# A change to a kernel

A Trainium2 kernel in raw Bass. Each change is traced through the code before it is run; then its result is given, and at the end why.

## The inputs

From the reference program:

~~~python
kernel_name = 'mk_conv_attn_hybrid_d2_conv_nchw128_r4_58730a'
~~~

The reference program's inputs, by name, type and shape:

~~~text
x: float32 [8, 32, 16, 16]
L0_conv_w_dw: float32 [16, 1, 5, 5]
L0_conv_ln_w: float32 [16]
L0_conv_w_off: float32 [3, 16]
L0_conv_wq: float32 [32, 32]
L0_conv_wk: float32 [32, 32]
L0_conv_wv: float32 [32, 32]
L0_conv_wo: float32 [32, 32]
L0_conv_rpe: float32 [4, 31, 31]
L1_ffn_gate_w: float32 [16, 32]
L1_ffn_gate_b: float32 [16]
L1_ffn_weight1: float32 [16, 33, 128]
L1_ffn_weight2: float32 [16, 129, 32]
~~~

## The kernel

This version passes the check below. Parts that the changes do not touch are left out, as marked.

~~~python
from contextlib import ExitStack
import numpy as np
import concourse.bass as bass
from concourse import mybir
F32 = mybir.dt.float32
BF16 = mybir.dt.bfloat16
U32 = mybir.dt.uint32
ALU = mybir.AluOpType
ACT = mybir.ActivationFunctionType
AX = mybir.AxisListType
P = 128
B, C = 8, 32
IMG = 16
M = IMG * IMG
NHALF = M // P
G = 2
# ... lines 17 to 19 left out
KS, STRIDE, PAD = 5, 4, 2
# ... lines 21 to 27 left out
NE, HID = 16, 128
E4 = P // C
EQ = NE // E4
TOPK = 8
NT = 2
B4 = B // NT
# ... lines 34 to 41 stand in the diff
SCORE_BOUND = float(C)
TAKEN = -3e38
SQRT_SET, LN_EXP_SET, GELU_SET = 3, 6, 10
SHUT = 2.0 ** 40
# ... lines 46 to 51 left out
CONST_COLS, NCONST = columns(
    ("same_b", B), ("eps", 1), ("bound", 1), ("head", HG), ("ref_x", 1), ("at_row", 4), ("at_pixel", 3),
    ("points", 2 * N),
    ("ident", P), ("center", P), ("avg", P),
    ("same_b4", NT * B), ("minus_b4", B4), ("row_b", B), ("row_slot", E4), ("frac_x", IMG), ("steps", MAXSHIFT),
    ("shut", P), ("center_c", P))
CONST_CUTS = (0, CONST_COLS["ident"][0], CONST_COLS["same_b4"][0], CONST_COLS["shut"][0], NCONST)
# ... lines 59 to 100 left out
def build(nc, x_in, consts_in, weights_in, w1_in, w2_in, out):
    with ExitStack() as ctx:
        def sb(name, shape, dt=F32):
            return ctx.enter_context(nc.sbuf_tensor(name, shape, dt))
        def sem(name):
            return ctx.enter_context(nc.semaphore(name))
        ps = ctx.enter_context(nc.psum_tensor("ps", [P, 8 * 512], F32))
        def bank(n, cols=512):
            return ps[:, 512 * n:512 * n + cols]
# ... lines 110 to 114 left out
        def const(name):
            lo, hi = CONST_COLS[name]
            return cst[:, lo:hi]
# ... lines 118 to 120 left out
        ident, same_b = const("ident"), const("same_b")
# ... lines 122 to 132 left out
        gate_blk = sb("gate_blk", [P, NT, NE, B])
# ... lines 134 to 155 left out
        vo = sb("vo", [P, G, NT, B4 * C])
# ... lines 157 to 179 left out
        d_prob = sb("d_prob", [P, NHALF, 32, N])
        prob_t = sb("prob_t", [P, NHALF, G, NT, P])
        x_nat = sb("x_nat", [P, NT, M])
        wo_sum = sb("wo_sum", [P, G])
# ... lines 184 to 207 stand in the diff
        g_sum = sb("g_sum", [P, 1])
        g_rec = sb("g_rec", [P, 1])
        chosen = sb("chosen", [P, M])
        top = sb("top", [P, TOPK])
        rest = sb("rest", [P, M])
        rec_row = sb("rec_row", [C, P])
        row_rec = sb("row_rec", [P, B])
        picked_t = sb("picked_t", [P, NHALF, P])
        pooled = sb("pooled", [P, EQ, E4, B])
        hidden_blk = sb("hidden_blk", [P, EQ, E4, E4, B])
        out2_blk = sb("out2_blk", [P, B, C])
        y_sb = sb("y_sb", [P, NT, M])
        xnt_ps = bank(0).rearrange("p (h g c) -> p h g c", h=NHALF, g=G)
# ... lines 221 to 243 stand in the diff
        lg_ps = ps[:, 3072:4096].rearrange("p (h g t k j) -> p h g t k j", h=NHALF, g=G, t=NT, k=HG)
        hid_ps = bank(3, P).rearrange("p (q e b) -> p q e b", q=EQ, e=E4)
        first_banks, second_banks = [(2, 3), (4, 5)], (6, 7)
        late_ps = ps[:, 1024:3072].rearrange("p (b h q) -> p b h q", b=B4, h=NHALF)
        def banks(pair, cols):
            return ps[:, 512 * pair[0]:512 * pair[0] + 1024].rearrange("p (b q) -> p b q", b=2)[:, :, 0:cols]
# ... lines 250 to 261 left out
        xn_turned, xn_tok_copied, x_nat_loaded = sem("xn_turned"), sem("xn_tok_copied"), sem("x_nat_loaded")
# ... lines 263 to 274 left out
        vo_done, vo_copied = sem("vo_done"), sem("vo_copied")
# ... lines 276 to 280 left out
        d_exp_ready, d_rec_ready = sem("d_exp_ready"), sem("d_rec_ready")
        d_prob_ready = [sem(f"d_prob_ready{h}") for h in range(NHALF)]
        prob_turned, prob_copied, att_done = sem("prob_turned"), sem("prob_copied"), sem("att_done")
        ln_c_ready, ln_sq_ready, ln_ss_ready, ln_log_ready, ln_rstd_ready = (
# ... lines 285 to 297 stand in the diff
        pooled_done, pooled_ready, hidden_done = sem("pooled_done"), sem("pooled_ready"), sem("hidden_done")
        hidden_ready = sem("hidden_ready")
        out2_done, out2_ready = sem("out2_done"), sem("out2_ready")
        y_done, y_ready = sem("y_done"), sem("y_ready")
        def conv_view(g, i):
            rows = qpad_ps[g][:, STRIDE * i:STRIDE * i + KS, :]
            return bass.AP(tensor=rows.tensor, offset=rows.offset,
                           ap=[list(rows.ap[0]), [STRIDE, NK], [PADIMG, KS], [1, KS]])
# ... lines 306 to 310 left out
        def tap(engine, product, g, window, shift, weights, x0=0):
            return engine.tensor_tensor(
                product[:, g, :, :, x0:], window[:, :, x0 + shift:IMG + shift].rearrange("p (y h) x -> p h y x", h=HG),
                weights[:, g, x0:].unsqueeze(1).unsqueeze(1).to_broadcast([P, HG, IMG, IMG - x0]), ALU.mult)
        def centred_ps(h):
            return att_ps[h].rearrange("p (b c) -> p b c", b=B)
# ... lines 317 to 327 stand in the diff
                cols = slice(CONST_CUTS[n], CONST_CUTS[n + 1])
                sp.dma_start(cst[:, cols], consts_in[:, cols]).then_inc(const_loaded[n], 16)
            sp.dma_start(x_sb[:, 0, :], x_in[0]).then_inc(x_loaded[0], 16)
            load_const(0)
# ... lines 332 to 336 left out
            for t in range(NT):
                for b in range(B4):
                    sp.dma_start(x_nat[C * b:C * b + C, t, :],
                                 x_in[:, GC * (B4 * t + b):GC * (B4 * t + b) + GC, :]).then_inc(x_nat_loaded, 16)
            sp.wait_ge(y_ready, 1)
            sp.dma_start(out[0], y_sb[:, 0, :]).then_inc(stored, 16)
            sp.wait_ge(stored, 32)
        @block.gpsimd
        def _(pool):
            steps = [0]
            def link(ins):
                steps[0] += 1
# ... lines 349 to 354 stand in the diff
            def blocks(dst, src, n_groups, width):
                return nc.gpsimd.tensor_tensor(
                    dst, src.unsqueeze(2).to_broadcast([P, n_groups, B, width]),
                    same_b.unsqueeze(1).unsqueeze(3).to_broadcast([P, n_groups, B, width]), ALU.mult)
# ... lines 359 to 363 left out
            same_b4 = const("same_b4").rearrange("p (t b) -> p t b", t=NT)
            rpe = weight("rpe").rearrange("p (g k) -> p g k", g=G)
            nc.gpsimd.tensor_tensor(
                rpe_blk[:, :, :, :], rpe.unsqueeze(2).to_broadcast([P, G, 4, HG * RPAD]),
                const("minus_b4").unsqueeze(1).unsqueeze(3).to_broadcast([P, G, 4, HG * RPAD]),
                ALU.mult).then_inc(rpe_blk_ready, 1)
            link(nc.gpsimd.tensor_scalar(wk_s[:, :, :], wkvo[:, 0], QK_SCALE, None, ALU.mult))
# ... lines 371 to 374 left out
            nc.gpsimd.tensor_copy(back_to_n[:, :].rearrange("p (r x) -> p x r", x=NK),
                                  ident.rearrange("p (x r) -> p x r", x=NK)).then_inc(back_to_n_ready, 1)
            pool.wait_ge(off_n_ready, 1)
            for g in range(G):
                blocks(woblk[:, g].unsqueeze(1), wkvo[:, 2, g].unsqueeze(1), 1, C).then_inc(wkvo_ready, 1)
            nc.gpsimd.tensor_tensor(
                gate_blk[:, :, :, :], weight("gate_w").unsqueeze(1).unsqueeze(3).to_broadcast([P, NT, NE, B]),
                same_b4.unsqueeze(2).to_broadcast([P, NT, NE, B]), ALU.mult).then_inc(gate_blk_ready, 1)
# ... lines 383 to 388 left out
            nc.gpsimd.tensor_tensor(odd[:, :], odd_over[:, :], over[:, :, 2], ALU.add).then_inc(masks_ready, 1)
# ... lines 390 to 392 left out
            link(nc.gpsimd.tensor_tensor(dist[:, :, :], frac[:, :].unsqueeze(2).to_broadcast([P, G, IMG]),
                                         const("frac_x").unsqueeze(1).to_broadcast([P, G, IMG]), ALU.subtract))
            nc.gpsimd.tensor_scalar(tap_next[:, :, :], dist[:, :, :], 0.0, None, ALU.max)
            link(nc.gpsimd.tensor_scalar(tap_prev[:, :, :], dist[:, :, :], -1.0, 0.0, ALU.mult, ALU.max))
            pool.wait_ge(hat_smp_ready, 1)
            for h in range(NHALF):
                nc.gpsimd.tensor_tensor(w_smp[:, h], hat_smp[:, h], hat_smp[:, 2], ALU.mult).then_inc(w_smp_ready, 1)
            link(nc.gpsimd.tensor_tensor(tap_both[:, :, :], tap_next[:, :, :], tap_prev[:, :, :], ALU.add))
            nc.gpsimd.tensor_scalar(tap_here[:, :, :], tap_both[:, :, :], -1.0, 1.0, ALU.mult,
                                    ALU.add).then_inc(taps_ready, 1)
# ... lines 403 to 405 left out
            tap(nc.gpsimd, right, 0, win, 1, tap_next).then_inc(part_ready[0], 1)
            tap(nc.gpsimd, here, 0, win, 0, tap_here).then_inc(part_ready[0], 1)
            pool.wait_ge(wo_c_ready, 1)
            for g in range(G):
# ... lines 410 to 436 stand in the diff
            act.dma_start(wts[:, 0:WEIGHT_CUT], weights_in[:, 0:WEIGHT_CUT]).then_inc(weights_loaded[0], 16)
            def load_table(functions):
                nc.scalar.add_instruction(mybir.InstLoadActFuncSet(
# ... lines 440 to 444 left out
            nc.scalar.activation(gn_std[:, :], meanvar[:, :, 1], ACT.Sqrt, bias=const("eps")).then_inc(gn_std_ready, 1)
            def copy_q(g):
                act.wait_ge(off_ready, g + 1)
                nc.scalar.activation(q_sb[:, g].rearrange("p (y x) -> p y x", y=IMG), q_ps[g],
                                     ACT.Copy).then_inc(q_copied, 1)
            act.wait_ge(xn_turned, 1)
            nc.scalar.activation(xn_tok[:, :, :, :], xnt_ps, ACT.Copy, scale=0.5).then_inc(xn_tok_copied, 1)
            copy_q(0)
            act.wait_ge(centered, 1)
            nc.scalar.activation(off_sq[:, :], cen_ps, ACT.Square).then_inc(squared, 1)
            act.wait_ge(var_done, 1)
            nc.scalar.activation(off_std[:, :], var_ps, ACT.Sqrt, bias=const("eps")).then_inc(off_std_ready, 1)
# ... lines 457 to 465 left out
            def distance(a, k, axis, place):
                act.wait_ge(points_ready, axis + 1)
                return nc.scalar.activation(a[:, k], points[:, axis], ACT.Abs, bias=const(place)[:, k:k + 1],
                                            scale=-1.0)
# ... lines 470 to 474 left out
            nc.scalar.activation(hat_smp[:, :, :], a_smp[:, :, :], ACT.Relu, bias=1.0, scale=-1.0).then_inc(
                hat_smp_ready, 1)
            act.wait_ge(off_done, 4)
            nc.scalar.activation(half_tanh[:, :], off_ps[2], ACT.Tanh, scale=0.5).then_inc(half_tanh_ready, 1)
            load_table(LN_EXP_SET)
            act.wait_ge(shifts_done, 1)
            nc.scalar.activation(win[:, :, :], row_ps[0][:, :, 0:IMG + 1], ACT.Copy).then_inc(win_copied, 1)
            def copy_heads(w, ready):
                for hh in range(HG):
                    nc.scalar.activation(kv[:, w, :, :, hh], kv_ps[w].rearrange("p g (t j) -> p g t j", t=NT), ACT.Copy,
                                         scale=const("head")[:, hh:hh + 1]).then_inc(ready, 1)
# ... lines 486 to 488 left out
            nc.scalar.activation(d_exp[:, 0], d_sub[:, 0], ACT.Exp).then_inc(d_exp_ready, 1)
# ... lines 490 to 492 left out
            nc.scalar.activation(d_exp[:, 1], d_sub[:, 1], ACT.Exp).then_inc(d_exp_ready, 1)
            act.wait_ge(vo_done, 1)
            nc.scalar.activation(vo_c[:, :, :, :], voc_ps, ACT.Copy).then_inc(vo_copied, 1)
            for h in range(NHALF):
                act.wait_ge(prob_turned, h + 1)
# ... lines 498 to 508 stand in the diff
                                     scale=float(C) ** -0.5).then_inc(ln_sq_ready, 1)
            def keep_centred(h):
                nc.scalar.activation(ln_c[:, h], centred_ps(h), ACT.Copy).then_inc(ln_c_ready, 1)
            square_centred(0)
# ... lines 513 to 519 stand in the diff
            keep_centred(1)
            def exponent(dst, scores):
                return nc.scalar.activation(dst, scores, ACT.Exp, bias=const("bound"))
            for h in range(NHALF):
                act.wait_ge(scores_done, h + 1)
                exponent(e_tok[:, 0:2, h], banks(first_banks[h], M)).then_inc(exp_ready, 1)
            act.wait_ge(scores_done, 3)
            exponent(e_tok[:, 2:4].rearrange("p b h q -> p b (h q)"), banks(second_banks, 512)).then_inc(exp_ready, 1)
            act.wait_ge(scores_done, 4)
# ... lines 529 to 554 stand in the diff
            nc.scalar.activation(hidden_diagonal(), hid_ps, ACT.Gelu).then_inc(hidden_ready, 1)
            act.wait_ge(y_done, 2)
            nc.scalar.activation(y_sb[:, 1, :], y_ps[1], ACT.Copy).then_inc(act_step, 1)
            act.wait_ge(act_step, 1)
            act.dma_start(out[1], y_sb[:, 1, :]).then_inc(stored, 16)
        @block.tensor
        def _(pe):
            mm = nc.tensor.matmul
            def nx_rows(nx):
                return slice(nx * P // NK, (nx + 1) * P // NK)
            def keep_busy(wait, n_bank):
                for _ in range(BUSY[wait]):
                    mm(bank(n_bank, P), zeros[:, :], zeros[:, :], start=True, stop=True)
            pe.wait_ge(zeros_set, 1)
            keep_busy("xn_ready", 7)
# ... lines 570 to 584 left out
            mm(cen_ps, const("center"), off[:, :], start=True, stop=True).then_inc(centered, 1)
            pe.wait_ge(squared, 1)
            mm(var_ps, const("avg"), off_sq[:, :], start=True, stop=True).then_inc(var_done, 1)
# ... lines 588 to 662 left out
            pe.wait_ge(x_nat_loaded, 16 * B)
# ... lines 664 to 677 left out
            keep_busy("d_prob_ready", 0)
            for h in range(NHALF):
                pe.wait_ge(d_prob_ready[h], 1)
                for g in range(G):
                    for t in range(NT):
                        first = 2 * B * g + B * t
                        last = nc.tensor.transpose(
                            pt_ps[:, h, g, t], d_prob[:, h, first:first + B].rearrange("p b n -> p (b n)"), ident)
                last.then_inc(prob_turned, 1)
            keep_busy("prob_copied", 7)
            pe.wait_ge(vo_copied, 1)
            for h in range(NHALF):
                pe.wait_ge(prob_copied, h + 1)
                for t in range(NT):
                    for g in range(G):
                        last = mm(att_ps[h][:, P * t:P * t + P], prob_t[:, h, g, t], vo_c[:, g, t],
# ... lines 694 to 705 stand in the diff
                          stop=True, skip_group_check=True)
            def score_first(h):
                for b in range(2):
                    last = score(bank(first_banks[h][b], M), b, h)
                return last
            def score_second(h):
                for b in range(2, 4):
                    last = score(bank(second_banks[b - 2])[:, M * h:M * h + M], b, h, start=(h == 0))
# ... lines 714 to 810 stand in the diff
                          pooled[:, q].rearrange("p e b -> p (e b)"), start=False, stop=True,
                          skip_group_check=True)
# ... lines 813 to 819 stand in the diff
                    last = mm(out2_ps[E4 * B * q:E4 * B * q + E4 * B],
# ... lines 821 to 832 stand in the diff
            def link(ins):
                steps[0] += 1
                ins.then_inc(dve_step, 1)
                dve.wait_ge(dve_step, steps[0])
            tt = nc.vector.tensor_tensor
            ts = nc.vector.tensor_scalar
            stt = nc.vector.scalar_tensor_tensor
            reduce = nc.vector.tensor_reduce
            nc.vector.memset(zeros[:, :], 0.0).then_inc(zeros_set, 1)
            nc.vector.memset(ps[:, 1024:2048], 0.0).then_inc(qpad_zeroed, 1)
            for g in range(G):
                dve.wait_ge(x_loaded[g], 16)
                link(nc.vector.bn_stats(stats[:, g], x_sb[:, g]))
# ... lines 846 to 849 left out
            tt(wblk[:, 0, 0],
               wq[:, 0].rearrange("p (g o) -> p g o", g=G).unsqueeze(2).to_broadcast([P, G, B, GC]),
               same_b.unsqueeze(1).unsqueeze(3).to_broadcast([P, G, B, GC]), ALU.mult).then_inc(wq_ready, 1)
            dve.wait_ge(gn_std_ready, 1)
            link(nc.vector.reciprocal(gn_rstd[:, :], gn_std[:, :]))
            for g in range(G):
                ts(xn[:, g], x_sb[:, g], meanvar[:, g, 0:1], gn_rstd[:, g:g + 1], ALU.subtract,
                   ALU.mult).then_inc(xn_ready, 1)
            dw = weight("dw").rearrange("p (a b) -> p a b", a=KS).unsqueeze(1).to_broadcast([P, NK, KS, KS])
            for g in range(G):
# ... lines 860 to 863 left out
                reduce(off[:, g * N:(g + 1) * N], taps[:, g].rearrange("p i j k -> p (i j) k"), AX.X,
                       ALU.add).then_inc(off_ready, 1)
# ... lines 866 to 871 left out
            tt(off_nblk[:, :, :, :], off_wblk[:, :, :, :], off_rstd[:, :, :].unsqueeze(2).to_broadcast([P, G, B, N]),
               ALU.mult).then_inc(off_n_ready, 1)
            dve.wait_ge(weights_loaded[1], 16)
            link(reduce(wo_sum[:, :], wkvo[:, 2], AX.X, ALU.add))
            stt(out=wo_c[:, :, :], in0=wo_sum[:, :].unsqueeze(2).to_broadcast([P, G, C]), scalar=-1.0 / C,
                in1=wkvo[:, 2], op0=ALU.mult, op1=ALU.add).then_inc(wo_c_ready, 1)
            for axis in range(2):
                dve.wait_ge(tanh_ready, axis + 1)
                stt(out=points[:, axis].rearrange("p (q n) -> p q n", n=N),
                    in0=th[:, axis].rearrange("p (q n) -> p q n", n=N), scalar=OFFSET,
                    in1=const("points")[:, axis * N:(axis + 1) * N].unsqueeze(1).to_broadcast([P, G * B, N]),
                    op0=ALU.mult, op1=ALU.add).then_inc(points_ready, 1)
            for k in range(4):
                dve.wait_ge(a_rel_ready, k + 1)
                ts(minus_hat_rel[:, k], a_rel[:, k], -1.0, 0.0, ALU.add, ALU.min).then_inc(hat_rel_ready, 1)
# ... lines 887 to 900 left out
            stt(out=xs[:, :, :].rearrange("p g n -> p (g n)"), in0=half_tanh[:, :], scalar=1.0,
                in1=xs_ps.rearrange("p g n -> p (g n)"), op0=ALU.add, op1=ALU.mult).then_inc(xs_ready, 1)
# ... lines 903 to 910 left out
            for h in range(NHALF):
                dve.wait_ge(logits_done, h + 1)
                link(reduce(d_max[:, h], lg_rows[h], AX.X, ALU.max))
                tt(d_sub[:, h], lg_rows[h], d_max[:, h].unsqueeze(2).to_broadcast([P, 32, N]),
                   ALU.subtract).then_inc(d_sub_ready, 1)
            for h in range(NHALF):
                dve.wait_ge(d_exp_ready, h + 1)
                link(reduce(d_sum[:, h], d_exp[:, h], AX.X, ALU.add))
                if h == 0:
                    nc.vector.reciprocal(d_rec[:, h], d_sum[:, h]).then_inc(d_rec_ready, 1)
                else:
                    link(nc.vector.reciprocal(d_rec[:, h], d_sum[:, h]))
                    by_denominator(nc.vector, h).then_inc(d_prob_ready[h], 1)
            def by_token(a):
                return a.unsqueeze(2).to_broadcast([P, B, C])
# ... lines 926 to 932 stand in the diff
                tt(t1[:, h], centred_ps(h) if h else ln_c[:, h], by_token(ln_rstd[:, 0, h]),
# ... lines 934 to 964 stand in the diff
                tt(g_tok[:, h], raw_ps[:, h], ln_rstd[:, 1, h].unsqueeze(1).to_broadcast([P, NE, B]),
                   ALU.mult).then_inc(g_tok_ready, 1)
            dve.wait_ge(g_done, 1)
            link(nc.vector.max(top[:, :], g_ps[0]))
            ts(g_low[:, :], top[:, 0:1], -1.0, None, ALU.mult).then_inc(g_low_ready, 1)
            nc.vector.match_replace(rest[:, :], top[:, :], g_ps[0], TAKEN).then_inc(g_low_ready, 1)
            dve.wait_ge(g_low_ready, 2)
            dve.wait_ge(g_exp_ready, 1)
            for h in range(NHALF):
                tokens = slice(P * h, P * h + P)
                stt(out=chosen[:, tokens], in0=rest[:, tokens], scalar=0.5 * TAKEN, in1=g_exp[:, tokens],
                    op0=ALU.is_le, op1=ALU.mult).then_inc(chosen_ready, 1)
                if h == 0:
# ... lines 978 to 989 stand in the diff
                tt(pooled[C * e:C * e + C, :, e, :],
# ... lines 991 to 1003 stand in the diff
    from concourse.bass_utils import run_bass_kernel_spmd
    x_rows = np.ascontiguousarray(np.asarray(x).reshape(B, G, GC, M).transpose(1, 0, 2, 3).reshape(G, P, M))
    w = np.zeros((P, NWEIGHT), np.float32)
# ... lines 1007 to 1038 left out
~~~

## The check

Each version is built for the chip and then run in the instruction-level simulator with its race detector on. The run must end, and the outputs must be finite and agree with the reference within bounds. A version can fail by a data race, a semaphore race, a deadlock, NaN or inf, wrong values, a read of memory that it has not written, or a refusal by the build. The simulator fills memory that was never written with NaN and refuses most reads of bytes that still belong to an earlier tile.

## Change 1, to the kernel above

~~~diff
--- before.py
+++ after.py
@@ -34,8 +34,8 @@
 EPS = 1e-5
 BUSY = {
     "xn_ready": 45, "off_ready": 22, "off_blk_ready": 28, "w_smp_ready": 20, "xs_ready": 8,
-    "d_prob_ready": 0, "prob_copied": 3, "t1_ready": 20, "t1_copied": 7, "g_tok_ready": 8,
-    "chosen_ready": 14, "hidden_ready": 3, "out2_ready": 2,
+    "d_prob_ready": 0, "prob_copied": 3, "t1_ready": 2, "t1_second": 3, "g_low_ready": 8,
+    "chosen_ready": 8, "pooled_ready": 10, "hidden_ready": 3, "out2_ready": 4,
 }
 QK_SCALE = float(DH) ** -0.5
 OFFSET = 1.0 / NK * 0.5 * (IMG - 1)
@@ -184,24 +184,26 @@
         wo_c = sb("wo_c", [P, G, C])
         woblk_c = sb("woblk_c", [P, G, B, C])
         vo_c = sb("vo_c", [P, G, NT, B4 * C])
-        x2 = sb("x2", [P, NHALF, B, C])
         ln_c = sb("ln_c", [P, NHALF, B, C])
         u = sb("u", [P, NHALF, B, C])
         ln_sq = sb("ln_sq", [P, NHALF, B, C + 1])
-        ln_ss = sb("ln_ss", [P, 2, NHALF, B])
+        ln_ss = sb("ln_ss", [P, NHALF, B])
         ln_log = sb("ln_log", [P, 2, NHALF, B])
         ln_rstd = sb("ln_rstd", [P, 2, NHALF, B])
-        c_scaled = sb("c_scaled", [P, NHALF, B, C])
-        u_sq = sb("u_sq", [P, NHALF, B, C + 1])
+        ones = sb("ones", [P, C])
+        c_t = sb("c_t", [P, NT, M])
+        x_conv = sb("x_conv", [P, NT, M])
+        sum_c = sb("sum_c", [P, NT, M])
+        u_sq = sb("u_sq", [P, NT, M])
+        sum_sq = sb("sum_sq", [P, NT, M])
+        sum_log = sb("sum_log", [P, NT, M])
+        sum_rec = sb("sum_rec", [P, NT, M])
+        o_t = sb("o_t", [P, NT, M])
+        res_t = sb("res_t", [P, NT, M])
         t1 = sb("t1", [P, NHALF, B, C])
         t1_t = sb("t1_t", [P, NT, M])
         e_tok = sb("e_tok", [P, B, NHALF, M])
-        e_sum = sb("e_sum", [P, B, NHALF])
-        e_fold = sb("e_fold", [P, 2, 2, M // 2])
-        e_rec = sb("e_rec", [P, B, NHALF])
         ut = sb("ut", [P, NT, M])
-        o_n = sb("o_n", [P, NHALF, B, C])
-        t2 = sb("t2", [P, NHALF, B, C])
         g_tok = sb("g_tok", [P, NHALF, NE, B])
         g_low = sb("g_low", [P, 1])
         g_exp = sb("g_exp", [P, M])
@@ -221,23 +223,27 @@
         off_ps = [bank(n, G * B * N) for n in (0, 1, 4)]
         row_ps = [ps[:, 1024 * g:1024 * g + 1024].rearrange("p (r c) -> p r c", c=RPAD) for g in range(G)]
         pt_ps = ps[:, 0:1024].rearrange("p (h g t m) -> p h g t m", h=NHALF, g=G, t=NT)
-        t1t_ps = [bank(h, NT * P).rearrange("p (t m) -> p t m", t=NT) for h in range(NHALF)]
-        ot_ps = [bank(t, M) for t in range(NT)]
-        y_ps = [bank(t, M) for t in range(NT)]
+        t1t_ps = [bank(6 + h, NT * P).rearrange("p (t m) -> p t m", t=NT) for h in range(NHALF)]
+        conv_ps = bank(0).rearrange("p (t m) -> p t m", t=NT)
+        ct_ps = bank(1).rearrange("p (t m) -> p t m", t=NT)
+        sum_ps = [bank(n, M) for n in (1, 7)]
+        ot_ps = [bank(n, M) for n in (6, 0)]
+        ss_ps = ps[:, 5 * 512 + M:5 * 512 + M + NHALF * B].rearrange("p (h b) -> p h b", h=NHALF)
+        y_ps = [bank(n, M) for n in (1, 5)]
         qpad_ps = [bank(2 + g, PADIMG * PADIMG).rearrange("p (y x) -> p y x", y=PADIMG) for g in range(G)]
         q_ps = [qpad_ps[g][:, PAD:PAD + IMG, PAD:PAD + IMG] for g in range(G)]
         att_ps = [bank(2 + h, B * C) for h in range(NHALF)]
-        raw_ps = bank(6, NHALF * P).rearrange("p (h e b) -> p h e b", h=NHALF, e=NE)
-        g_ps = [bank(n, M) for n in (3, 7)]
+        raw_ps = bank(5, NHALF * P).rearrange("p (h e b) -> p h e b", h=NHALF, e=NE)
+        g_ps = [bank(n, M) for n in (3, 2)]
         xs_ps = bank(4, G * P).rearrange("p (g n) -> p g n", g=G)
         kv_ps = [bank(n, G * P).rearrange("p (g n) -> p g n", g=G) for n in (5, 4)]
         vo_ps = bank(5).rearrange("p (g t j) -> p g t j", g=G, t=NT)
         voc_ps = bank(4).rearrange("p (g t j) -> p g t j", g=G, t=NT)
-        u_ps = [bank(4 + t, NHALF * P).rearrange("p (h b c) -> p h b c", h=NHALF, b=B4) for t in range(NT)]
-        pickt_ps = [bank(n, P) for n in (4, 5)]
-        recrow_ps = bank(6, P)[0:C]
+        u_ps = bank(4).rearrange("p (t h b c) -> p t h b c", t=NT, h=NHALF, b=B4)
+        pickt_ps = [bank(n, P) for n in (4, 7)]
+        recrow_ps = bank(2, P)[0:C]
         out2_ps = bank(7, C)
-        pool_ps = bank(2, P)[0:C]
+        pool_ps = ps[0:C, 4 * 512 + M:4 * 512 + M + P]
         cen_ps = bank(6, G * N)
         var_ps = bank(7, G * N)
         tx_ps = ps[:, 7 * 512 + 64:7 * 512 + 64 + G]
@@ -285,13 +291,15 @@
             sem("ln_c_ready"), sem("ln_sq_ready"), sem("ln_ss_ready"), sem("ln_log_ready"), sem("ln_rstd_ready"))
         t1_ready, t1_turned = sem("t1_ready"), sem("t1_turned")
         t1_copied = [sem(f"t1_copied{h}") for h in range(NHALF)]
-        folded_ready = sem("folded_ready")
-        scores_done, exp_ready, e_sum_ready = sem("scores_done"), sem("exp_ready"), sem("e_sum_ready")
-        e_rec_ready = sem("e_rec_ready")
-        ut_done, ut_copied, u_turned, x2_ready = sem("ut_done"), sem("ut_copied"), sem("u_turned"), sem("x2_ready")
-        u_copied, raw_done, g_tok_ready, u_sum_ready = sem("u_copied"), sem("raw_done"), sem("g_tok_ready"), sem("u_sum_ready")
-        t2_ready, g_done = sem("t2_ready"), sem("g_done")
-        c_scaled_ready = [sem(f"c_scaled_ready{t}") for t in range(NT)]
+        ones_set, c_turned, c_copied = sem("ones_set"), sem("c_turned"), sem("c_copied")
+        conv_done, x_conv_ready = sem("conv_done"), sem("x_conv_ready")
+        scores_done, exp_ready = sem("scores_done"), sem("exp_ready")
+        sums_done, sum_c_ready, ot_done, ut_ready = sem("sums_done"), sem("sum_c_ready"), sem("ot_done"), sem("ut_ready")
+        sum_sq_ready, u_sq_ready, ss_done = sem("sum_sq_ready"), sem("u_sq_ready"), sem("ss_done")
+        sum_log_ready, sum_rec_ready = sem("sum_log_ready"), sem("sum_rec_ready")
+        o_t_ready, res_ready = sem("o_t_ready"), sem("res_ready")
+        u_turned, u_copied, raw_done, g_tok_ready = sem("u_turned"), sem("u_copied"), sem("raw_done"), sem("g_tok_ready")
+        g_done = sem("g_done")
         g_low_ready, g_exp_ready = sem("g_low_ready"), sem("g_exp_ready")
         chosen_ready, picked_turned, picked_copied = sem("chosen_ready"), sem("picked_turned"), sem("picked_copied")
         g_rec_ready, rec_spread = sem("g_rec_ready"), sem("rec_spread")
@@ -317,11 +325,6 @@
         def by_denominator(engine, h):
             return engine.tensor_tensor(d_prob[:, h], d_exp[:, h], d_rec[:, h].unsqueeze(2).to_broadcast([P, 32, N]),
                                         ALU.mult)
-        def scale_by_sum(engine, t):
-            batches = slice(B4 * t, B4 * t + B4)
-            return engine.tensor_tensor(
-                c_scaled[:, :, batches], ln_c[:, :, batches],
-                e_sum[:, batches].rearrange("p b h -> p h b").unsqueeze(3).to_broadcast([P, NHALF, B4, C]), ALU.mult)
         @block.sync
         def _(sp):
             def load_const(n):
@@ -349,6 +352,7 @@
                 ins.then_inc(pool_step, 1)
                 pool.wait_ge(pool_step, steps[0])
             nc.gpsimd.memset(ln_sq[:, :, :, C:C + 1], EPS).then_inc(eps_set, 1)
+            nc.gpsimd.memset(ones[:, :], 1.0).then_inc(ones_set, 1)
             nc.gpsimd.memset(left[:, :, :, :, 0:1], 0.0).then_inc(left_edge_zeroed, 1)
             nc.gpsimd.memset(pooled[:, :, :, :], 0.0).then_inc(pooled_zeroed, 1)
             nc.gpsimd.memset(hidden_blk[:, :, :, :, :], 0.0).then_inc(hidden_zeroed, 1)
@@ -410,27 +414,6 @@
                 blocks(woblk_c[:, g].unsqueeze(1), wo_c[:, g].unsqueeze(1), 1, C).then_inc(wkvo_ready, 1)
             pool.wait_ge(d_rec_ready, 1)
             by_denominator(nc.gpsimd, 0).then_inc(d_prob_ready[0], 1)
-            def fold(n, e):
-                return nc.gpsimd.tensor_tensor(e_fold[:, n], e[:, :, 0:M // 2], e[:, :, M // 2:], ALU.add)
-            pool.wait_ge(exp_ready, 3)
-            fold(0, e_tok[:, 3]).then_inc(folded_ready, 1)
-            pool.wait_ge(exp_ready, 4)
-            fold(1, e_tok[:, 6:8, 0]).then_inc(folded_ready, 1)
-            pool.wait_ge(ln_c_ready, NHALF)
-            pool.wait_ge(e_sum_ready, NHALF + 2)
-            scale_by_sum(nc.gpsimd, 0).then_inc(c_scaled_ready[0], 1)
-            pool.wait_ge(u_copied, NT)
-            pool.wait_ge(ln_rstd_ready, NHALF + 1)
-            for h in range(NHALF):
-                nc.gpsimd.tensor_tensor(t2[:, h], u[:, h], ln_rstd[:, 1, h].unsqueeze(2).to_broadcast([P, B, C]),
-                                        ALU.mult).then_inc(t2_ready, 1)
-            pool.wait_ge(e_rec_ready, 1)
-            for h in range(NHALF):
-                last = nc.gpsimd.tensor_tensor(
-                    o_n[:, h], u[:, h], e_rec[:, :, h].unsqueeze(2).to_broadcast([P, B, C]), ALU.mult)
-            link(last)
-            for h in range(NHALF):
-                nc.gpsimd.tensor_tensor(x2[:, h], o_n[:, h], ln_c[:, h], ALU.subtract).then_inc(x2_ready, 1)
         @block.scalar
         def _(act):
             act.dma_start(x_sb[:, 1, :], x_in[1]).then_inc(x_loaded[1], 16)
@@ -498,11 +481,11 @@
                 nc.scalar.activation(prob_t[:, h], pt_ps[:, h], ACT.Copy).then_inc(prob_copied, 1)
             act.wait_ge(vo_done, 2)
             nc.scalar.activation(vo[:, :, :, :], vo_ps, ACT.Copy).then_inc(vo_copied, 1)
-            def inverse_root(k, h):
-                act.wait_ge(ln_ss_ready, NHALF * k + h + 1)
-                nc.scalar.activation(ln_log[:, k, h], ln_ss[:, k, h], ACT.Ln).then_inc(ln_log_ready, 1)
-                act.wait_ge(ln_log_ready, NHALF * k + h + 1)
-                nc.scalar.activation(ln_rstd[:, k, h], ln_log[:, k, h], ACT.Exp, scale=-0.5).then_inc(ln_rstd_ready, 1)
+            def inverse_root(h):
+                act.wait_ge(ln_ss_ready, h + 1)
+                nc.scalar.activation(ln_log[:, 0, h], ln_ss[:, h], ACT.Ln).then_inc(ln_log_ready, 1)
+                act.wait_ge(ln_log_ready, h + 1)
+                nc.scalar.activation(ln_rstd[:, 0, h], ln_log[:, 0, h], ACT.Exp, scale=-0.5).then_inc(ln_rstd_ready, 1)
             def square_centred(h):
                 act.wait_ge(att_done, h + 1)
                 nc.scalar.activation(ln_sq[:, h, :, 0:C], centred_ps(h), ACT.Square,
@@ -513,7 +496,7 @@
             keep_centred(0)
             square_centred(1)
             for h in range(NHALF):
-                inverse_root(0, h)
+                inverse_root(h)
             act.wait_ge(t1_turned, 1)
             nc.scalar.activation(t1_t[:, :, 0:P], t1t_ps[0], ACT.Copy).then_inc(t1_copied[0], 1)
             act.wait_ge(t1_ready, NHALF)
@@ -529,26 +512,33 @@
             for h in range(NHALF):
                 exponent(e_tok[:, B4:, h], late_ps[:, :, h]).then_inc(exp_ready, 1)
             def square_sums(t):
-                batches = slice(B4 * t, B4 * t + B4)
-                act.wait_ge(u_turned, t + 1)
-                nc.scalar.activation(u_sq[:, :, batches, 0:C], u_ps[t], ACT.Square,
-                                     scale=float(C) ** -0.5).then_inc(ln_sq_ready, 1)
-            for t in range(NT):
-                act.wait_ge(ut_done, t + 1)
-                nc.scalar.activation(ut[:, t], ot_ps[t], ACT.Copy).then_inc(ut_copied, 1)
-                if t == 0:
-                    square_sums(0)
+                act.wait_ge(sum_c_ready, t + 1)
+                nc.scalar.activation(sum_sq[:, t], sum_ps[t], ACT.Square, scale=EPS ** 0.5).then_inc(sum_sq_ready, 1)
+            def square_u(t):
+                act.wait_ge(ut_ready, t + 1)
+                nc.scalar.activation(u_sq[:, t], ut[:, t], ACT.Square).then_inc(u_sq_ready, 1)
+            def log_sums(t):
+                act.wait_ge(sum_c_ready, t + 1)
+                nc.scalar.activation(sum_log[:, t], sum_ps[t], ACT.Ln).then_inc(sum_log_ready, 1)
+            square_sums(0)
+            square_u(0)
             square_sums(1)
-            act.wait_ge(ln_ss_ready, NHALF + NT)
-            nc.scalar.activation(ln_log[:, 1], ln_ss[:, 1], ACT.Ln).then_inc(ln_log_ready, 1)
+            log_sums(0)
+            square_u(1)
+            act.wait_ge(ss_done, 1)
+            nc.scalar.activation(ln_log[:, 1], ss_ps, ACT.Ln, scale=-1.0 / C).then_inc(ln_log_ready, 1)
             act.wait_ge(ln_log_ready, NHALF + 1)
             nc.scalar.activation(ln_rstd[:, 1], ln_log[:, 1], ACT.Exp, scale=-0.5).then_inc(ln_rstd_ready, 1)
-            for t in range(NT):
-                nc.scalar.activation(u[:, :, B4 * t:B4 * t + B4], u_ps[t], ACT.Copy).then_inc(u_copied, 1)
+            act.wait_ge(u_turned, 1)
+            nc.scalar.activation(u[:, :, :, :].rearrange("p h (t b) c -> p t h b c", t=NT), u_ps, ACT.Copy).then_inc(
+                u_copied, 1)
+            log_sums(1)
             act.wait_ge(g_done, 2)
             act.wait_ge(g_low_ready, 1)
             nc.scalar.activation(g_exp[:, :], g_ps[1], ACT.Exp, bias=g_low[:, 0:1],
                                  accum_out=g_sum[:, 0:1]).then_inc(g_exp_ready, 1)
+            act.wait_ge(sum_log_ready, NT)
+            nc.scalar.activation(sum_rec[:, :, :], sum_log[:, :, :], ACT.Exp, scale=-1.0).then_inc(sum_rec_ready, 1)
             load_table(GELU_SET)
             act.wait_ge(hidden_zeroed, 1)
             act.wait_ge(hidden_done, 1)
@@ -694,12 +684,31 @@
                                   start=False, stop=(g == G - 1), skip_group_check=True)
                 last.then_inc(att_done, 1)
             t1_rows = t1[:, :, :, :].rearrange("p h b c -> p h (b c)")
-            keep_busy("t1_ready", 6)
-            for h in range(NHALF):
+            c_rows = ln_c[:, :, :, :].rearrange("p h b c -> p h (b c)")
+            def convolve(t, g):
+                return mm(conv_ps[:, t].rearrange("p (h m) -> p h m", h=NHALF), vo[:, g, t], prob_t[:, :, g, t],
+                          start=(t == 0 and g == 0), stop=(g == G - 1), skip_group_check=True)
+            def turn_c(h):
+                pe.wait_ge(ln_c_ready, h + 1)
+                for t in range(NT):
+                    last = mm(ct_ps[:, t, h * P:(h + 1) * P], c_rows[:, h, P * t:P * t + P], ident,
+                              start=(h == 0 and t == 0), stop=True, is_transpose=True, skip_group_check=True)
+                return last
+            def turn_t1(h):
                 pe.wait_ge(t1_ready, h + 1)
                 for t in range(NT):
                     last = nc.tensor.transpose(t1t_ps[h][:, t], t1_rows[:, h, P * t:P * t + P], ident)
                 last.then_inc(t1_turned, 1)
+            pe.wait_ge(vo_copied, 2)
+            for g in range(G):
+                convolve(0, g)
+            turn_c(0)
+            keep_busy("t1_ready", 5)
+            turn_t1(0)
+            keep_busy("t1_second", 5)
+            turn_t1(1)
+            convolve(1, 0)
+            turn_c(1).then_inc(c_turned, 1)
             def score(scores, b, h, start=True):
                 rows = slice(C * (b % B4), C * (b % B4) + C)
                 return mm(scores, t1_t[rows, b // B4, h * P:(h + 1) * P], t1_t[rows, b // B4, :], start=start,
@@ -714,97 +723,111 @@
                 return last
             def attend(b, h):
                 rows = slice(C * (b % B4), C * (b % B4) + C)
-                return mm(ot_ps[b // B4][rows], t1[:, h, b], e_tok[:, b, h], start=(h == 0), stop=False,
+                return mm(ot_ps[b // B4][rows], t1[:, h, b], e_tok[:, b, h], start=(h == 0), stop=(h == NHALF - 1),
                           skip_group_check=True)
-            def add_residual(t):
-                rows = c_scaled[:, :, B4 * t:B4 * t + B4].rearrange("p h b c -> p h (b c)")
-                pe.wait_ge(c_scaled_ready[t], 1)
+            def add_up(b, h):
+                rows = slice(C * (b % B4), C * (b % B4) + C)
+                return mm(sum_ps[b // B4][rows], ones[:, :], e_tok[:, b, h], start=(h == 0), stop=(h == NHALF - 1),
+                          skip_group_check=True)
+            def sum_squares(squares, t, start=False):
                 for h in range(NHALF):
-                    last = mm(ot_ps[t][:, h * P:(h + 1) * P], rows[:, h], ident, start=False, stop=(h == NHALF - 1),
-                              is_transpose=True, skip_group_check=True)
-                last.then_inc(ut_done, 1)
+                    last = mm(ss_ps[:, h, B4 * t:B4 * t + B4], squares[:, t, h * P:(h + 1) * P], const("minus_b4"),
+                              start=(start and h == 0), stop=True, skip_group_check=True)
+                return last
             def turn_back(t):
-                pe.wait_ge(ut_copied, t + 1)
                 for h in range(NHALF):
-                    last = nc.tensor.transpose(bank(4 + t)[:, h * P:(h + 1) * P], ut[:, t, h * P:(h + 1) * P], ident)
-                last.then_inc(u_turned, 1)
+                    last = mm(bank(4)[:, M * t + h * P:M * t + (h + 1) * P], ut[:, t, h * P:(h + 1) * P], ident,
+                              start=(t == 0 and h == 0), stop=True, is_transpose=True, skip_group_check=True)
+                return last
             def raw_logits(t):
                 for h in range(NHALF):
                     last = mm(raw_ps[:, h].rearrange("p e b -> p (e b)"), ut[:, t, h * P:(h + 1) * P],
-                              gate_blk[:, t].rearrange("p e b -> p (e b)"), start=(t == 0 and h == 0),
+                              gate_blk[:, t].rearrange("p e b -> p (e b)"), start=False,
                               stop=(t == NT - 1), skip_group_check=True)
                 return last
-            keep_busy("t1_copied", 6)
-            pe.wait_ge(ln_c_ready, NHALF)
-            pe.wait_ge(vo_copied, 2)
             for h in range(NHALF):
                 pe.wait_ge(t1_copied[h], 1)
             score_first(0).then_inc(scores_done, 1)
             score_second(0)
             score_first(1).then_inc(scores_done, 1)
             score_second(1).then_inc(scores_done, 1)
+            convolve(1, 1).then_inc(conv_done, 1)
+            pe.wait_ge(ones_set, 1)
+            pe.wait_ge(c_copied, NT)
+            pe.wait_ge(exp_ready, 1)
+            for b in range(2):
+                add_up(b, 0)
             pe.wait_ge(exp_ready, NHALF)
             for h in range(NHALF):
                 for b in range(B4, B):
                     last = score(late_ps[:, b - B4, h], b, h, start=(h == 0))
             last.then_inc(scores_done, 1)
+            for b in range(2):
+                add_up(b, 1)
             pe.wait_ge(exp_ready, NHALF + 1)
             for h in range(NHALF):
+                for b in range(2, B4):
+                    last = add_up(b, h)
+            last.then_inc(sums_done, 1)
+            for h in range(NHALF):
                 for b in range(B4):
-                    attend(b, h)
+                    last = attend(b, h)
+            last.then_inc(ot_done, 1)
+            pe.wait_ge(x_conv_ready, 1)
             for h in range(NHALF):
                 pe.wait_ge(exp_ready, NHALF + 1 + h + 1)
                 for b in range(B4, B):
-                    attend(b, h)
-            add_residual(0)
-            turn_back(0)
-            add_residual(1)
+                    last = add_up(b, h)
+                if h == NHALF - 1:
+                    last.then_inc(sums_done, 1)
+                for b in range(B4, B):
+                    last = attend(b, h)
+            last.then_inc(ot_done, 1)
+            pe.wait_ge(sum_sq_ready, 1)
+            sum_squares(sum_sq, 0, start=True)
+            pe.wait_ge(u_sq_ready, 1)
+            sum_squares(u_sq, 0)
+            pe.wait_ge(sum_sq_ready, NT)
+            sum_squares(sum_sq, 1)
             pe.wait_ge(gate_blk_ready, 1)
             raw_logits(0)
-            turn_back(1)
+            pe.wait_ge(ut_ready, NT)
             raw_logits(1).then_inc(raw_done, 1)
-            for n in range(2):
+            pe.wait_ge(u_sq_ready, NT)
+            sum_squares(u_sq, 1).then_inc(ss_done, 1)
+            def bias(n):
                 mm(g_ps[n], ident, weight("gate_b").to_broadcast([P, M]), start=True, stop=False, skip_group_check=True)
-            def add_values(t):
-                for g in range(G):
-                    mm(y_ps[t].rearrange("p (h m) -> p h m", h=NHALF), vo[:, g, t], prob_t[:, :, g, t],
-                       start=(g == 0), stop=False, skip_group_check=True)
-            keep_busy("g_tok_ready", 2)
-            for h in range(NHALF):
+            def turn_logits(n, h):
                 pe.wait_ge(g_tok_ready, h + 1)
-                last = mm(g_ps[0][:, h * P:(h + 1) * P], g_tok[:, h].rearrange("p e b -> p (e b)"), ident, start=False,
+                return mm(g_ps[n][:, h * P:(h + 1) * P], g_tok[:, h].rearrange("p e b -> p (e b)"), ident, start=False,
                           stop=(h == NHALF - 1), is_transpose=True, skip_group_check=True)
-            last.then_inc(g_done, 1)
-            for h in range(NHALF):
-                last = mm(g_ps[1][:, h * P:(h + 1) * P], g_tok[:, h].rearrange("p e b -> p (e b)"), ident, start=False,
-                          stop=(h == NHALF - 1), is_transpose=True, skip_group_check=True)
-            last.then_inc(g_done, 1)
-            for t in range(NT):
-                add_values(t)
+            bias(0)
+            turn_back(0)
+            turn_back(1).then_inc(u_turned, 1)
+            turn_logits(0, 0)
+            turn_logits(0, 1).then_inc(g_done, 1)
+            bias(1)
+            turn_logits(1, 0)
+            turn_logits(1, 1).then_inc(g_done, 1)
+            keep_busy("g_low_ready", 5)
             pe.wait_ge(g_low_ready, 2)
             mm(hid_ps.rearrange("p q e b -> p (q e) b"), ident, weight("bias1").unsqueeze(2).to_broadcast([P, NE, B]),
                start=True, stop=False, skip_group_check=True)
-            keep_busy("chosen_ready", 2)
+            keep_busy("chosen_ready", 5)
             for h in range(NHALF):
                 pe.wait_ge(chosen_ready, h + 1)
                 nc.tensor.transpose(pickt_ps[h], chosen[:, h * P:(h + 1) * P], ident).then_inc(picked_turned, 1)
             pe.wait_ge(g_rec_ready, 1)
             mm(recrow_ps, g_rec[:, 0:1].to_broadcast([P, C]), ident, start=True, stop=True).then_inc(rec_spread, 1)
             for h in range(NHALF):
-                pe.wait_ge(t2_ready, h + 1)
+                pe.wait_ge(u_copied, 1)
                 pe.wait_ge(picked_copied, h + 1)
                 for b in range(B):
-                    last = mm(pool_ps[:, NE * b:NE * b + NE], t2[:, h, b, :], picked_t[:, h, b::B],
+                    last = mm(pool_ps[:, NE * b:NE * b + NE], u[:, h, b, :], picked_t[:, h, b::B],
                               start=(h == 0 and b == 0), stop=(h == NHALF - 1), skip_group_check=True)
             last.then_inc(pooled_done, 1)
-            x2_rows = x2[:, :, :, :].rearrange("p h b c -> p h (b c)")
-            pe.wait_ge(x2_ready, NHALF)
-            for t in range(NT):
-                for h in range(NHALF):
-                    mm(y_ps[t][:, h * P:(h + 1) * P], x2_rows[:, h, P * t:P * t + P], ident,
-                       start=False, stop=False, is_transpose=True, skip_group_check=True)
             pe.wait_ge(w1_loaded, 16)
-            mm(y_ps[0], ident, x_nat[:, 0], start=False, stop=False, skip_group_check=True)
+            keep_busy("pooled_ready", 5)
             pe.wait_ge(pooled_ready, E4)
             for q in range(EQ):
                 last = mm(hid_ps[:, q].rearrange("p e b -> p (e b)"), w1_sb[:, q, :],
@@ -813,7 +836,7 @@
             last.then_inc(hidden_done, 1)
             mm(out2_ps, ident, weight("bias2"), start=True, stop=False, skip_group_check=True)
             pe.wait_ge(w2_loaded, 16)
-            keep_busy("hidden_ready", 4)
+            keep_busy("hidden_ready", 5)
             pe.wait_ge(hidden_ready, 1)
             for e in range(E4):
                 for q in range(EQ):
@@ -821,12 +844,13 @@
                               hidden_blk[:, q, e].rearrange("p f b -> p (f b)"), w2_sb[:, E4 * q + e],
                               start=False, stop=(e == E4 - 1), skip_group_check=True)
             last.then_inc(out2_done, 1)
-            mm(y_ps[1], ident, x_nat[:, 1], start=False, stop=False, skip_group_check=True)
+            pe.wait_ge(res_ready, 1)
+            mm(y_ps[1], ident, res_t[:, 1], start=True, stop=False, skip_group_check=True)
             keep_busy("out2_ready", 6)
             for t in range(NT):
                 pe.wait_ge(out2_ready, t + 1)
                 mm(y_ps[t], out2_blk[:, B4 * t:B4 * t + B4].rearrange("p b o -> p (b o)"), chosen[:, :],
-                   start=False, stop=True, skip_group_check=True).then_inc(y_done, 1)
+                   start=(t == 0), stop=True, skip_group_check=True).then_inc(y_done, 1)
         @block.vector
         def _(dve):
             steps = [0]
@@ -926,7 +950,7 @@
             dve.wait_ge(eps_set, 1)
             for h in range(NHALF):
                 dve.wait_ge(ln_sq_ready, h + 1)
-                reduce(ln_ss[:, 0, h], ln_sq[:, h], AX.X, ALU.add).then_inc(ln_ss_ready, 1)
+                reduce(ln_ss[:, h], ln_sq[:, h], AX.X, ALU.add).then_inc(ln_ss_ready, 1)
             dve.wait_ge(ln_c_ready, 1)
             for h in range(NHALF):
                 dve.wait_ge(ln_rstd_ready, h + 1)
@@ -934,31 +958,19 @@
                    ALU.mult).then_inc(t1_ready, 1)
             dve.wait_ge(t1_turned, 2)
             nc.vector.tensor_copy(t1_t[:, :, P:], t1t_ps[1]).then_inc(t1_copied[1], 1)
-            for h in range(NHALF):
-                dve.wait_ge(exp_ready, h + 1)
-                reduce(e_sum[:, 0:2, h], e_tok[:, 0:2, h], AX.X, ALU.add).then_inc(e_sum_ready, 1)
-            def add_up(sums, e):
-                return reduce(sums, e, AX.X, ALU.add)
-            dve.wait_ge(exp_ready, 3)
-            add_up(e_sum[:, 2], e_tok[:, 2])
-            dve.wait_ge(folded_ready, 1)
-            add_up(e_sum[:, 3], e_fold[:, 0]).then_inc(e_sum_ready, 2)
-            dve.wait_ge(exp_ready, 4)
-            add_up(e_sum[:, 4:6, 0], e_tok[:, 4:6, 0])
-            dve.wait_ge(folded_ready, 2)
-            add_up(e_sum[:, 6:8, 0], e_fold[:, 1]).then_inc(e_sum_ready, 1)
-            dve.wait_ge(exp_ready, 5)
-            add_up(e_sum[:, B4:, 1], e_tok[:, B4:, 1]).then_inc(e_sum_ready, 1)
-            dve.wait_ge(e_sum_ready, NHALF + 4)
-            sums = e_sum[:, :, :].rearrange("p b h -> p h b")
-            scale_by_sum(nc.vector, 1).then_inc(c_scaled_ready[1], 1)
-            stt(out=u_sq[:, :, :, C], in0=sums, scalar=EPS, in1=sums, op0=ALU.mult, op1=ALU.mult).then_inc(u_sum_ready, 1)
-            dve.wait_ge(u_sum_ready, 1)
+            dve.wait_ge(c_turned, 1)
             for t in range(NT):
-                batches = slice(B4 * t, B4 * t + B4)
-                dve.wait_ge(ln_sq_ready, NHALF + t + 1)
-                reduce(ln_ss[:, 1, :, batches], u_sq[:, :, batches], AX.X, ALU.add).then_inc(ln_ss_ready, 1)
-            nc.vector.reciprocal(e_rec[:, :, :], e_sum[:, :, :]).then_inc(e_rec_ready, 1)
+                nc.vector.tensor_copy(c_t[:, t], ct_ps[:, t]).then_inc(c_copied, 1)
+            dve.wait_ge(conv_done, 1)
+            dve.wait_ge(x_nat_loaded, 16 * B)
+            tt(x_conv[:, :, :], conv_ps, x_nat[:, :, :], ALU.add).then_inc(x_conv_ready, 1)
+            for t in range(NT):
+                dve.wait_ge(c_copied, t + 1)
+                dve.wait_ge(sums_done, t + 1)
+                tt(sum_c[:, t], sum_ps[t], c_t[:, t], ALU.mult).then_inc(sum_c_ready, 1)
+                dve.wait_ge(sum_c_ready, t + 1)
+                dve.wait_ge(ot_done, t + 1)
+                tt(ut[:, t], ot_ps[t], sum_c[:, t], ALU.add).then_inc(ut_ready, 1)
             dve.wait_ge(raw_done, 1)
             dve.wait_ge(ln_rstd_ready, NHALF + 1)
             for h in range(NHALF):
@@ -978,12 +990,17 @@
                     nc.vector.reciprocal(g_rec[:, :], g_sum[:, :]).then_inc(g_rec_ready, 1)
             for h in range(NHALF):
                 dve.wait_ge(picked_turned, h + 1)
-                nc.vector.tensor_copy(picked_t[:, h], pickt_ps[h]).then_inc(picked_copied, 1)
+                tt(picked_t[:, h].rearrange("p (e b) -> p e b", b=B), pickt_ps[h].rearrange("p (e b) -> p e b", b=B),
+                   ln_rstd[:, 1, h].unsqueeze(1).to_broadcast([P, NE, B]), ALU.mult).then_inc(picked_copied, 1)
             dve.wait_ge(g_rec_ready, 1)
             dve.wait_ge(const_loaded[2], 16)
             ts(row_rec[:, :], const("row_b"), g_rec[:, 0:1], None, ALU.mult)
             dve.wait_ge(rec_spread, 1)
             link(nc.vector.tensor_copy(rec_row[:, :], recrow_ps))
+            def divide(t):
+                dve.wait_ge(sum_rec_ready, 1)
+                return tt(o_t[:, t], ot_ps[t], sum_rec[:, t], ALU.mult).then_inc(o_t_ready, 1)
+            divide(0)
             dve.wait_ge(pooled_zeroed, 1)
             dve.wait_ge(pooled_done, 1)
             for e in range(E4):
@@ -991,13 +1008,19 @@
                    pool_ps.rearrange("p (b q e) -> p e q b", q=EQ, e=E4)[:, e],
                    rec_row[:, :].rearrange("p (q e b) -> p e q b", q=EQ, e=E4)[:, e],
                    ALU.mult).then_inc(pooled_ready, 1)
+            divide(1)
+            dve.wait_ge(x_conv_ready, 1)
+            for n, t in enumerate((1, 0)):
+                dve.wait_ge(o_t_ready, NT if t else 1)
+                tt(res_t[:, t], o_t[:, t], x_conv[:, t], ALU.add).then_inc(res_ready, 1)
             dve.wait_ge(out2_done, 1)
             for t in range(NT):
                 batches = slice(B4 * t, B4 * t + B4)
                 tt(out2_blk[:, batches], out2_ps.unsqueeze(1).to_broadcast([P, B4, C]),
                    row_rec[:, batches].unsqueeze(2).to_broadcast([P, B4, C]), ALU.mult).then_inc(out2_ready, 1)
             dve.wait_ge(y_done, 1)
-            nc.vector.tensor_copy(y_sb[:, 0, :], y_ps[0]).then_inc(y_ready, 1)
+            dve.wait_ge(res_ready, NT)
+            tt(y_sb[:, 0, :], y_ps[0], res_t[:, 0], ALU.add).then_inc(y_ready, 1)
 def kernel(x, L0_conv_w_dw, L0_conv_ln_w, L0_conv_w_off, L0_conv_wq, L0_conv_wk, L0_conv_wv, L0_conv_wo, L0_conv_rpe,
            L1_ffn_gate_w, L1_ffn_gate_b, L1_ffn_weight1, L1_ffn_weight2):
     import concourse.bacc as bacc
~~~

### Trace

1. Hunks in order.
- BUSY: new keys `t1_second`, `g_low_ready`, `pooled_ready`; `t1_copied` and `g_tok_ready` go.
- SBUF: x2, c_scaled, e_sum, e_fold, e_rec, o_n, t2 go. ones, c_t, x_conv, sum_c, sum_sq, sum_log, sum_rec, o_t, res_t come. u_sq and ln_ss are reshaped.
- PSUM: t1t 6/7, conv 0, ct 1, sum 1/7, ot 6/0, y 1/5, raw and ss 5, g 3/2, u 4, pickt 4/7, recrow 2, pool 4 (columns 256..383).
- Semaphores are renamed, and `scale_by_sum` goes.
- Pool: the ones memset comes; fold, scaling, t2, o_n and x2 go.
- Scalar: squares, logs, one u copy, sum_rec.
- PE: convolve, turn_c, add_up, sum_squares, new order.
- Vector: c_t, x_conv, sum_c, ut, scaled picked_t, divide, res_t, final add.

2. Names. Do removed buffers or semaphores survive in printed lines? `ln_ss[:, h]` is used by both reduce and `inverse_root`. The `u_copied` wait is now 1, with one increment. `ln_rstd_ready` gets 2 + 1, so `NHALF + 1` = 3 is met. All keep_busy keys printed exist in BUSY. SBUF growth is nine buffers of 2 KiB less about 12 KiB, roughly 6 KiB net; the total cannot be formed.

3. Banks 0 and 1 at the start. pt_ps lies there; PE passed `prob_copied` 2 before `convolve(0, 0)`, which starts bank 0 and clears its bits. `convolve(1, 0)` has start False on columns 256..511, bits clear, so it overwrites; `convolve(1, 1)` adds. turn_c starts only at h=0, t=0; the other three pieces fall on clear columns. vo is covered by `pe.wait_ge(vo_copied, 2)`.

4. The filler on bank 5: `keep_busy("t1_ready", 5)` lands on vo_ps, whose read is covered by that same wait. turn_t1 writes banks 6 and 7, formerly lg_ps; both reads precede d_prob, which PE awaited. Scalar copies bank 6, Vector bank 7.

5. Circular wait around c? Scalar: keep_centred(0), square(1), both roots, t1_t copy after `t1_turned` 1, then `t1_ready` 2, then keep_centred(1). PE: turn_c(0), turn_t1(0), turn_t1(1), turn_c(1) waiting `ln_c_ready` 2. Vector produces t1 from ln_rstd, independent of PE. No cycle. score_first(0) writes banks 2 and 3; the removed `ln_c_ready` wait is replaced by the one in `turn_c(1)`, and `t1_ready` 2 covers Vector's read of bank 3.

6. Scores and sums. exp 1 and 2 free banks 2..5 for late_ps; exp 3 frees 6 and 7. add_up(0..1, 0) writes bank 1 after `c_copied` 2, so ct_ps has been read. Quadrant b%4 starts at h=0 and adds at h=1. add_up(2..3) follows exp 3, then sums_done 1. attend goes to bank 6, free. In the second half bank 7 is free since exp 3, and bank 0 after `x_conv_ready`. The waits are 4 and 5, matching the exponent counts. Vector's x_conv needs conv_done, issued before any sum, and `x_nat_loaded` 128, which 8 DMAs of 16 supply. No deadlock.

7. Does Scalar collide with Vector on sum_ps? Vector reads sum_ps[t] and increments `sum_c_ready`; square_sums and log_sums wait on it. Vector's next reads are bank 6, then 7, then 0, while Scalar is on 1, then 7 only after sum_c_ready 2. Closed. The Trainium skill (PSUM) makes even read against read in one bank and quadrant a collision, so these waits matter.

8. Bank 5: raw_ps at 0..255, ss_ps at 256..271. Its late_ps part is read by exp 5. `sum_squares(sum_sq, 0, start=True)` starts once at h=0 and clears all quadrants. h=1, t=1 and raw_logits(0) then overwrite clear columns; u_sq and raw_logits(1) add. This is the one-start idiom the Trainium skill's PSUM page describes. After raw_done PE still writes bank 5 (u_sq, t=1). Might Vector read raw_ps then? Its `dve.wait_ge(ln_rstd_ready, NHALF + 1)` follows ss_done and Scalar's ss_ps read, closing both pairs. The later filler in bank 5 follows `g_tok_ready` 2.

9. Variance: sum_sq is EPS·s² on all 32 channel rows; the sum over C times 1/C yields EPS·s² plus mean u². The sign needs minus_b4 to be -1 on its batch block, with Ln scale `-1.0 / C`. The constant's values are left out; its name and the minus_hat product agree. Its load: Pool read it for rpe_blk before producing d_prob[0], and PE waited `d_prob_ready[0]`, so the load is ordered.

10. Bank 4: u_ps starts at t=0, h=0, after exp 5. The u copy's views have four free dimensions, b and c adjacent in both, so the shape likely gives no refusal.

11. g_ps: bank 3 then bank 2, each with bias start and transposed adds. hid_ps in bank 3 waits `g_low_ready` 2; recrow in bank 2 waits g_rec_ready, after g_exp. Expert pooling: picked_t columns are (e b), multiplied by rstd over b, and read `b::B` against u of the same b. That equals the old t2 product. chosen itself stays unscaled for y.

12. Attention result: previously x2 = u/s - c = ot/s. Now o_t = ot · exp(-ln s). s comes from e_tok summed over partitions, where it was summed over the free axis; the score matrix is symmetric, so they agree. It contains the self term, so Ln is finite given the bound bias. x_conv holds vo and x. All terms of y occur once.

13. Tail: res_t[1] comes first and waits `o_t_ready` 2, so both divides have read banks 6 and 0 before PE passes `res_ready` 1. Then `keep_busy("out2_ready", 6)` is safe. y_ps[1] starts with res_t in bank 5, no start intervenes, and the t=1 matmul adds. y_ps[0] in bank 1 starts; log_sums(0) precedes hidden_ready on Scalar. Vector adds res_t[:, 0] after `res_ready` 2. out2_ps in bank 7 follows picked_copied 2.

14. Operands: every new Vector tensor_tensor has one PSUM input, and Pool touches SBUF only. Same-engine reads of sum_c, o_t and sum_log have their waits.

15. No fault was found. The riskiest new sharing is bank 5 between raw_ps and ss_ps, closed by the `ln_rstd_ready` wait of 3. What stays open is the unseen sign of minus_b4 and the SBUF total. The forecast is a pass.

Verdict before the run: it passes the check (chance of passing: 86 in 100).

### Result

The version passed the check. It also gave the right result on a Trainium2 chip.

## Why change 1 passed

A near version failed with a data race:

~~~text
PsumBankConflict: PSUM bank conflict (core 0): Activation READ(ps) and the earlier DVE READ(ps) both use PSUM bank 1, partitions 0-31, and nothing orders them: the earlier instruction is DVE instruction #60 and engine Activation is only synchronized with DVE instructions through #58.
Prior Instruction I-878 : DVE TensorTensor wait:S[sums_done]>=1 out=[dt.float32@sum_c_set:[[512, 128], [1, 256]]] in=[dt.float32@ps_set+512:[[4096, 128], [1, 256]], dt.float32@c_t_set:[[512, 128], [1, 256]]] op=AluOpType.mult  update:S[sum_c_ready]++1
[cut]
~~~

From that version to this one (the hunks that bear on the fault; 6 others are left out):

~~~diff
--- before.py
+++ after.py
@@ -518,5 +513,5 @@
                 exponent(e_tok[:, B4:, h], late_ps[:, :, h]).then_inc(exp_ready, 1)
             def square_sums(t):
-                act.wait_ge(sums_done, t + 1)
+                act.wait_ge(sum_c_ready, t + 1)
                 nc.scalar.activation(sum_sq[:, t], sum_ps[t], ACT.Square, scale=EPS ** 0.5).then_inc(sum_sq_ready, 1)
             def square_u(t):
@@ -524,5 +519,5 @@
                 nc.scalar.activation(u_sq[:, t], ut[:, t], ACT.Square).then_inc(u_sq_ready, 1)
             def log_sums(t):
-                act.wait_ge(sums_done, t + 1)
+                act.wait_ge(sum_c_ready, t + 1)
                 nc.scalar.activation(sum_log[:, t], sum_ps[t], ACT.Ln).then_inc(sum_log_ready, 1)
             square_sums(0)
~~~

The riskiest place is the new double use of `sum_ps`. Vector reads it in `tt(sum_c[:, t], sum_ps[t], c_t[:, t], ALU.mult)`, and Scalar reads the same bank in `square_sums` and `log_sums`. Both Scalar functions open with `act.wait_ge(sum_c_ready, t + 1)`, which Vector raises only when its own read completes.

In the near version the two functions waited on `sums_done`, the same semaphore that releases Vector. The message shows the result: the Vector TensorTensor with `S[sums_done]>=1`, reading `ps_set+512` and writing `sum_c_set`, is DVE #60, while Activation is ordered only through #58. Both read bank 1, partitions 0-31. The Activation line is cut from the message; by bank and by Scalar's order it is likely `square_sums(0)`.

The rule comes from the message and from the Trainium skill's PSUM page: two different engines on one bank and quadrant conflict, two reads included. The page reports error 1004 and mostly wrong read data on trn2; the near version on a chip is not run.

Bank 5 holds `raw_ps` and `ss_ps` under one `start=True`. Vector's read of `raw_ps` waits for `ln_rstd_ready` 3, after `ss_done` and Scalar's read.

The trace in hindsight. The forecast was right. Step 7 decided it: it asked whether Scalar and Vector meet on `sum_ps`, closed that with the `sum_c_ready` waits, and cited read against read as a collision. Step 15 then named bank 5 as the riskiest place, though the near version broke at step 7's place.

Recounted, one step is false in a detail: step 14 says that every new Vector tensor_tensor has one PSUM input, but `tt(res_t[:, t], o_t[:, t], x_conv[:, t], ALU.add)` has none. None has two, so its conclusion stands. The SBUF growth of step 2 comes to 6016 bytes per partition, with `u_sq` counted among the nine buffers.

Step 9 rested on the left-out values of `minus_b4`, and step 2 could not form the SBUF total. The pass settles both: the sign gives right values and the space suffices. The chip run confirms the result on trn2.

To carry over. When a second engine is given a read of a PSUM bank that another engine also reads, check that its wait is on the first reader's completion, not only on the matmul that released both.
